# Softmax denominators in attention: the spreading copies from `den_row` to `den_spread` move from the sync queue to the scalar engine's queue

A Trainium2 kernel in raw Bass, reviewed for correctness before it was run.

## The reference

~~~python
import numpy as np
import jax
import jax.numpy as jnp
def _softmax(x, axis=-1):
    return jax.nn.softmax(x, axis=axis)
def _gelu(x):
    return jax.nn.gelu(x, approximate=True)
def _silu(x):
    return jax.nn.silu(x)
def _sigmoid(x):
    return jax.nn.sigmoid(x)
def _layernorm(x, axis=-1, eps=1e-05):
    m = jnp.mean(x, axis=axis, keepdims=True)
    v = jnp.var(x, axis=axis, keepdims=True)
    return (x - m) / jnp.sqrt(v + eps)
def _scatter_add(tgt, idx, src, axis=0):
    return tgt.at[idx].add(src)
def _segment_sum(src, seg, n):
    return jax.ops.segment_sum(src, seg, n)
kernel_name = 'mk_seq_preln_d1_jaxref_r4_92ee07'
def setup_inputs(seed: int=0):
    np.random.seed(seed)
    _w = jnp.asarray
    def _L0_attn_setup():
        import jax, jax.numpy as jnp
        import numpy as np
        B, L, IN_DIM = (4, 512, 256)
        H, D = (16, 64)
        OUT_DIM = 256
        key = jax.random.key(seed)
        k1, k2, k3 = jax.random.split(key, 3)
        inputs = jax.random.normal(k1, (B, L, IN_DIM), dtype=jnp.float32)
        W_qkv = jax.random.normal(k2, (IN_DIM, 3 * H * D), dtype=jnp.float32) * IN_DIM ** (-0.5)
        W_out = jax.random.normal(k3, (H * D, OUT_DIM), dtype=jnp.float32) * (H * D) ** (-0.5)
        return {'inputs': inputs, 'W_qkv': W_qkv, 'W_out': W_out}
    _L0_attn_in = _L0_attn_setup()
    def _L0_ffn_setup():
        import jax, jax.numpy as jnp
        import numpy as np
        ALPHA = 1.0
        key = jax.random.key(seed)
        ks = jax.random.split(key, 7)
        B, S, IN, OUT = (8, 2048, 256, 256)
        RANK, DDIM, UDIM = (4, 100, 50)
        return {'hidden_states': jax.random.normal(ks[0], (B, S, IN), dtype=jnp.float32), 'W': jax.random.normal(ks[1], (OUT, IN), dtype=jnp.float32) * 0.02, 'b': jax.random.normal(ks[2], (OUT,), dtype=jnp.float32) * 0.02, 'lora_down': jax.random.normal(ks[3], (RANK, DDIM), dtype=jnp.float32) * 0.1, 'lora_up': jax.random.normal(ks[4], (UDIM, RANK), dtype=jnp.float32) * 0.1, 'down_aux': jax.random.normal(ks[5], (DDIM, IN), dtype=jnp.float32) * 0.03, 'up_aux': jax.random.normal(ks[6], (OUT, UDIM), dtype=jnp.float32) * 0.03}
    _L0_ffn_in = _L0_ffn_setup()
    _d = {'L0_attn_inputs': _L0_attn_in['inputs'], 'L0_attn_W_qkv': _L0_attn_in['W_qkv'], 'L0_attn_W_out': _L0_attn_in['W_out'], 'L0_ffn_W': _L0_ffn_in['W'], 'L0_ffn_b': _L0_ffn_in['b'], 'L0_ffn_lora_down': _L0_ffn_in['lora_down'], 'L0_ffn_lora_up': _L0_ffn_in['lora_up'], 'L0_ffn_down_aux': _L0_ffn_in['down_aux'], 'L0_ffn_up_aux': _L0_ffn_in['up_aux']}
    _x0 = _d['L0_attn_inputs']
    _d['L0_attn_inputs'] = jax.random.normal(jax.random.fold_in(jax.random.key(seed), 1), (2, 2048, 256), dtype=_x0.dtype)
    del _x0
    return _d
def reference(L0_attn_inputs, L0_attn_W_qkv, L0_attn_W_out, L0_ffn_W, L0_ffn_b, L0_ffn_lora_down, L0_ffn_lora_up, L0_ffn_down_aux, L0_ffn_up_aux):
    def _L0_attn_ref(inputs, W_qkv, W_out):
        import jax, jax.numpy as jnp
        import numpy as np
        B, L, IN_DIM = (4, 512, 256)
        H, D = (16, 64)
        OUT_DIM = 256
        b, l, _ = inputs.shape
        qkv = inputs @ W_qkv
        q, k, v = jnp.split(qkv, 3, axis=-1)
        q = q.reshape(b, l, H, D)
        k = k.reshape(b, l, H, D)
        v = v.reshape(b, l, H, D)
        score = jnp.einsum('bihd,bjhd->bijh', q, k) / D ** 0.5
        mask = jnp.tril(jnp.ones((l, l), dtype=score.dtype))[None, :, :, None]
        masked_score = score * mask + 1e+30 * (mask - 1.0)
        wmat = jax.nn.softmax(masked_score, axis=2)
        out = jnp.einsum('bijh,bjhd->bihd', wmat, v).reshape(b, l, H * D)
        return out @ W_out
    def _L0_ffn_ref(hidden_states, W, b, lora_down, lora_up, down_aux, up_aux):
        import jax, jax.numpy as jnp
        import numpy as np
        ALPHA = 1.0
        lilora_weight = up_aux @ (lora_up @ (lora_down @ down_aux))
        base = jnp.einsum('bsi,oi->bso', hidden_states, W) + b
        delta = jnp.einsum('bsi,oi->bso', hidden_states, lilora_weight)
        return base + ALPHA * delta
    x = L0_attn_inputs
    x = x + _L0_attn_ref(_layernorm(x, axis=-1), L0_attn_W_qkv, L0_attn_W_out)
    x = x + _L0_ffn_ref(_layernorm(x, axis=-1), L0_ffn_W, L0_ffn_b, L0_ffn_lora_down, L0_ffn_lora_up, L0_ffn_down_aux, L0_ffn_up_aux)
    return x
_drawn_inputs = setup_inputs
def setup_inputs(seed=0):
    import zlib
    import numpy as np
    out = dict(_drawn_inputs(seed))
    spreads = {}
    factors = {'L0_ffn_b': 2.939,
     'L0_ffn_lora_down': 3.004,
     'L0_ffn_lora_up': 3.341,
     'L0_ffn_down_aux': 3.105,
     'L0_ffn_up_aux': 3.089}
    for name, (base, spread) in spreads.items():
        noise = np.random.default_rng([zlib.crc32(name.encode()), seed]).standard_normal(out[name].shape)
        drawn = base * np.exp(spread * noise) if base else spread * noise
        out[name] = jnp.asarray(drawn.astype(out[name].dtype))
    for name, factor in factors.items():
        out[name] = (out[name] * factor).astype(out[name].dtype)
    return out
~~~

## The kernel before

This version passed the check below.

Parts that the change does not touch are left out, as marked.

~~~python
from contextlib import ExitStack
import concourse.bass as bass
from concourse import mybir
P = 128
F32 = mybir.dt.float32
F32R = mybir.dt.float32r
BF16 = mybir.dt.bfloat16
ALU = mybir.AluOpType
ACT = mybir.ActivationFunctionType
AX = mybir.AxisListType
HEADS = 16
TILE = 512
NB = TILE // P
EPS = 1e-5
STAGES = 3
DEN = TILE // 2
LOADS = 2
PARTS = 4
LOWEST = -3.0e38
def halves(ap):
    return ap.bitcast(F32)
def refined_rstd(nc, dve, chain, at, var_eps, root, rstd, work):
# ... lines 23 to 32 left out
ROOT_LINKS = 5
# ... lines 34 to 37 left out
CONSTANTS = 17
def make_constants(nc, pool, consts, filled):
# ... lines 40 to 49 left out
    H = P // 2
# ... lines 51 to 70 left out
def project_qkv(nc, x, w_qkv, q_t, k_t, v, consts, lead, L):
    tokens, cin = x.shape
    C = cin // P
    hd = w_qkv.shape[1] // 3
    tiles = tokens // TILE
    QK = 2 * hd // P
    VH = hd // TILE
    GROUPS = QK + NB * VH
    BANKS = 4
    W_PARTS = 3 * hd // TILE
    w_cols = lambda p: slice(p * TILE, (p + 1) * TILE)
    HALF = GROUPS // 2
    assert GROUPS % BANKS == 0 and HALF % STAGES == 0 and tiles % 2 == 0 and BANKS % 2 == 0
    D = P // 2
    KB = L // P
    PIECE = L // LOADS
    PIECE_TILES = PIECE // TILE
    head = lambda h: slice(h * D, (h + 1) * D)
    chunks = [(ib, c) for ib in range(KB) for c in range(ib // NB + 1)]
    CH = len(chunks)
    K_GROUP = QK // 2
    LOADED_AT, CAST_AT, CHUNKS_FROM = 14, 6, 11
# ... lines 93 to 100 left out
    TURN_AT = after
    PLACE_AT = (after[0] + 1, 2)
    assert TURN_AT < (tiles - 1, 0) and PIECE_TILES * LOADS < tiles
    ctx = ExitStack()
    with ctx:
        sb = lambda name, shape, dt=F32: ctx.enter_context(nc.sbuf_tensor("a_" + name, shape, dt))
        sem = lambda name: ctx.enter_context(nc.semaphore("a_" + name))
# ... lines 108 to 121 left out
        turned = ctx.enter_context(nc.psum_tensor("a_turned", [P, C, TILE], F32))
        made = ctx.enter_context(nc.psum_tensor("a_made", [P, BANKS, TILE], F32))
        rowwise = ctx.enter_context(nc.psum_tensor("a_rowwise", [P, 2, TILE], F32))
# ... lines 125 to 142 left out
        def sink(T, g):
            if g < QK:
                dst, row = (q_t, g) if g < QK // 2 else (k_t, g - QK // 2)
                return dst[row * P:(row + 1) * P, bass.ds(T * TILE, TILE)]
            nb, half = divmod(g - QK, VH)
            return v[bass.ds(T * TILE + nb * P, P), half * TILE:(half + 1) * TILE]
        with nc.Block() as block:
            @block.sync
# ... lines 151 to 209 left out
            def _(pe):
# ... lines 211 to 218 left out
                def group(T, u, g, first=False):
# ... lines 220 to 224 left out
                    for c in range(C):
                        for a, b in (("hi", "hi"), ("lo", "hi"), ("hi", "lo")):
# ... lines 227 to 230 left out
                            else:
                                nb, half = divmod(g - QK, VH)
                                lhs = xt[:, c, nb * P:(nb + 1) * P]
                                rhs = w[:, c, 2 * hd + half * TILE:2 * hd + (half + 1) * TILE]
                            last = nc.tensor.matmul(out, lhs, rhs, start=(k == 0), stop=(k == 3 * C - 1))
                            k += 1
# ... lines 237 to 318 left out
            def _(dve):
# ... lines 320 to 322 left out
                LINKS = 2 + ROOT_LINKS
# ... lines 324 to 394 left out
            def _(pool):
                make_constants(nc, pool, consts, constants)
                nc.gpsimd.memset(shift[:], 0.0).then_inc(lead["shift_cleared"], 1)
                for p in range(LOADS):
                    for which in range(2):
                        pool.wait_ge(lead["split_hi"], 2 * p + which + 1)
                        for half in range(PIECE_TILES):
                            part = slice(p * PIECE + half * TILE, p * PIECE + (half + 1) * TILE)
                            lo, hi = (q_lo, q_hi) if which else (k_lo, k_hi)
                            nc.gpsimd.tensor_tensor(lo[:, part], raw[:, p, which, half * TILE:(half + 1) * TILE],
                                                    halves(hi[:, part]), ALU.subtract).then_inc(lead["split_lo"], 1)
def plan_chunks(chunks, nb, tiles, first_late):
# ... lines 407 to 431 left out
def attention(nc, q_t, k_t, v, o_t, r_t, w_out, batches, scale, consts, lead, tail):
    hd, tokens = q_t.shape
    L = tokens // batches
    D = hd // HEADS
    assert 2 * D == P and batches == 2
    PAIRS = HEADS // 2
    TI = L // TILE
    KB = L // P
    PIECE = L // LOADS
    units = [(t, j) for t in range(TI) for j in range(NB * (t + 1))]
    U = len(units)
    off_of = lambda t, j: max(0, j - NB * t) * P
    chunks = [(ib, c) for ib in range(KB) for c in range(ib // NB + 1)]
    CH = len(chunks)
    CMAX = KB // NB
    HI_SLOTS = [(0, 1), (2, 3)]
    LO_SLOTS = [3, 8, 9, 10, 11, 20, 21, 22]
    plan = plan_chunks(chunks, NB, TI, PIECE // P)
    order = [k for at in plan for here in at for k in here]
    turn_of = {k: n for n, k in enumerate(order)}
    LAST_CHUNK_PAIR = max(i for i, at in enumerate(plan) if any(at))
    DIAG = NB * TI
    LAST_ITEM = 2 * PAIRS - 1
    RING = 3
    starts = {NB * t * (t + 1) // 2: t for t in range(TI)}
    def late_tile(n, s, previous):
        t = starts.get(s)
        if t is None or (t == 0 and not previous):
            return []
        return [(n, t - 1)] if t else [(n - 1, TI - 1)]
    def ring_uses(following):
        uses = []
        for s in range(0, U, 2):
# ... lines 465 to 468 left out
            if s in starts:
                uses.append(("denom", (starts[s] - 1) % TI))
        return uses
    ring_banks, at = {}, 0
# ... lines 473 to 489 left out
    LATE_FULL = (0, 1, 2, 6)
# ... lines 491 to 518 left out
    AHEAD = 2
    PR = 8
    LOS = 2 * TI
    assert U % PR == 0 and U % 2 == 0 and LOS == len(LO_SLOTS)
    head = lambda h: slice(h * D, (h + 1) * D)
    late_keys = lambda h, side: consts["late_keys"][head(h), side + 1 - h, :]
    early_queries = lambda h, side: consts["early_queries"][head(h), side + 1 - h, :]
    ctx = ExitStack()
    with ctx:
        sb = lambda name, shape, dt=F32: ctx.enter_context(nc.sbuf_tensor("b_" + name, shape, dt))
        ps = lambda name, shape: ctx.enter_context(nc.psum_tensor("b_" + name, shape, F32))
        sem = lambda name: ctx.enter_context(nc.semaphore("b_" + name))
        tail["dve_ops"] = dve_ops
        split = [lead["split"], sb("split1", [P, 4, L], F32R)]
        k_hi, k_lo, q_hi, q_lo = ([split[u][:, i, :] for u in range(2)] for i in range(4))
        shift = [lead["shift"], sb("shift1", [P, L], BF16)]
        v_in = [lead["v_in"], sb("v_in1", [P, KB, P])]
        raw = [lead["raw"][:, i, :, :] for i in range(LOADS)]
        probs = [sb(f"probs{i}", [P, 2, TILE]) for i in range(PR)]
        sum_pool = sb("sum_pool", [P, 2, TILE])
        o_raw, o_norm, recip, sum_dve = tail["o_raw"], tail["o_norm"], tail["recip"], tail["sum_dve"]
        den_row, den_spread, recip_spread = tail["den_row"], tail["den_spread"], tail["recip_spread"]
        KC = hd // P
        parts = [slice(p * KC // PARTS, (p + 1) * KC // PARTS) for p in range(PARTS)]
        wo_halves = [slice(0, KC // 2), slice(KC // 2, KC)]
        WO_SLOTS = (4, 5)
        PART_SLOTS = [12 + 3 * p for p in range(PARTS)]
        part_max, neg_max = lead["part_max"], lead["neg_max"]
        max_high, max_low = lead["max_high"], lead["max_low"]
        scores = [ps(f"scores{i}", [P, 2, TILE]) for i in range(2)]
        ring = ps("ring", [P, RING, TILE])
        o_acc = ps("o_acc", [P, TILE])
        raw_loaded = lead["raw_loaded"]
        v_loaded = [lead["v_loaded"], sem("v_loaded1")]
        shift_cleared = lead["shift_cleared"]
        split_hi, split_lo = lead["split_hi"], lead["split_lo"]
        chunk_made, chunk_reduced = lead["chunk_made"], lead["chunk_reduced"]
        neg_max_ready, max_turned, max_rows_ready = lead["neg_max_ready"], lead["max_turned"], lead["max_rows_ready"]
        max_placed = [lead["max_placed"], sem("max_placed1")]
        scores_made = sem("scores_made")
        exp_done = sem("exp_done")
        pv_done = sem("pv_done")
        pool_added = sem("pool_added")
        o_copied, o_ready, o_stored = tail["o_copied"], tail["o_ready"], tail["o_stored"]
        dve_added, denom_made = tail["dve_added"], tail["denom_made"]
        den_copied, den_moved, inverted = tail["den_copied"], tail["den_moved"], tail["inverted"]
        inverse_stored, recip_loaded = tail["inverse_stored"], tail["recip_loaded"]
        wo_loaded = sem("wo_loaded")
        def split_diff(eng, vec, m, u, i):
            part, which = divmod(i, 2)
            p, half = divmod(part, TI // LOADS)
            cols = slice(part * TILE, (part + 1) * TILE)
            inner = slice(half * TILE, (half + 1) * TILE)
            lo, hi = (q_lo, q_hi) if which else (k_lo, k_hi)
            eng.wait_ge(split_hi, m * 2 * LOADS + 2 * p + which + 1)
            vec.tensor_tensor(lo[u][:, cols], raw[p][:, which, inner], halves(hi[u][:, cols]),
                              ALU.subtract).then_inc(split_lo, 1)
        with nc.Block() as block:
            @block.sync
            def _(sp):
                def load_piece(item, p):
                    pair, b = item
                    cols = slice(b * L + p * PIECE, b * L + (p + 1) * PIECE)
                    for i, src in enumerate((k_t, q_t)):
                        sp.dma_start(raw[p][:, i, :], src[bass.ds(pair * P, P), cols]).then_inc(raw_loaded[p], 16)
                def load_v(item):
                    pair, b = item
                    src = v[b * L:(b + 1) * L, bass.ds(pair * P, P)].rearrange("(j p) c -> p j c", p=P)
                    sp.dma_start(v_in[b][:], src).then_inc(v_loaded[b], 16)
                def store_o(n, item, t):
                    pair, b = item
                    wait_apart(sp, o_ready, n * TI + t + 1 + 2, o_stored, 1)
                    cols = slice(b * L + t * TILE, b * L + (t + 1) * TILE)
                    sp.dma_start(o_t[bass.ds(pair * P, P), cols], o_norm[:]).then_inc(o_stored, 16)
                def invert(n, t):
                    wait_apart(sp, den_copied, n * TI + t + 2, o_stored, 1)
                    for c in range(4):
                        h, half = divmod(c, 2)
                        sp.dma_start(den_spread[half * D:(half + 1) * D, h, :], den_row[c * P // 4:c * P // 4 + 1, :].rearrange(
                            "o (p i) -> o p i", i=NB)).then_inc(den_moved, 16)
                    wait_apart(sp, inverted, n * TI + t + 1, o_stored, 1)
                    sp.dma_start(r_t[t].rearrange("h (p i) -> p h i", i=NB), recip_spread[:]).then_inc(inverse_stored, 16)
                    wait_apart(sp, inverse_stored, (n * TI + t + 1) * 16, o_stored, 1)
                    for h in range(2):
                        sp.dma_start(recip[h * D:(h + 1) * D, :], r_t[t, h:h + 1, :].broadcast_to([D, TILE])
                                     ).then_inc(recip_loaded, 16)
                def load_first_o(first, past):
                    sp.wait_ge(split_lo, LOS * (LAST_ITEM + 1))
                    sp.wait_ge(o_stored, 16 * TI * LAST_ITEM + 1)
                    for p in range(first, past):
                        ks = parts[p]
                        sp.dma_start(tail["o_in"][0][:, ks, :], o_t[ks.start * P:ks.stop * P, 0:TILE].rearrange(
                            "(k p) t -> p k t", p=P)).then_inc(tail["first_loaded"][p], 16)
                def load_second_o():
                    sp.dma_start(tail["o_in"][1][:], o_t[:, TILE:2 * TILE].rearrange("(k p) t -> p k t", p=P)
                                 ).then_inc(tail["o_loaded"][1], 16)
                def place_max(m, u):
                    wait_apart(sp, max_rows_ready, m + 1, shift_cleared, 2)
                    for h in range(2):
                        for i, rows in enumerate((max_high, max_low)):
                            sp.dma_start(shift[u][h * D + i:h * D + i + 1, :].rearrange("o (b i) -> o b i", i=P),
                                         rows[h * KB:(h + 1) * KB, :]).then_inc(max_placed[u], 16)
                def item(pair, u, following, second, previous=True):
                    n = pair * 2 + u
                    nxt = (pair + u, 1 - u)
                    if following:
                        wait_apart(sp, pv_done, n * U + 1 + PR, o_stored, 1)
                        load_v(nxt)
                    if previous:
                        invert(n - 1, TI - 1)
                        store_o(n - 1, (pair - 1 + u, 1 - u), TI - 1)
                    if not following:
                        load_first_o(0, 2)
                    invert(n, 0)
                    store_o(n, (pair, u), 0)
                    for p in range(LOADS):
                        if second:
                            wait_apart(sp, split_lo, (n + 1) * LOS + (p + 1) * (LOS // LOADS), o_stored, 1)
                            load_piece((pair + 1, u), p)
                        if not following:
                            if p == 0:
                                load_first_o(2, PARTS)
                            else:
                                load_second_o()
                        invert(n, p + 1)
                        store_o(n, (pair, u), p + 1)
                    if following:
                        place_max(n + 1, 1 - u)
                sp.sem_inc(o_stored, 1)
                for of_engine in lead["stored"]:
                    for of_stage in of_engine:
                        sp.wait_ge(of_stage, lead["all_stored"])
                sp.dma_start(consts["wo_raw"][:], w_out.rearrange("(k p) n -> p k n", p=P)).then_inc(wo_loaded, 16)
                for n in range(2 * PAIRS):
                    item(n // 2, n % 2, n < LAST_ITEM, n + 1 < LAST_ITEM, n > 0)
            @block.tensor
            def _(pe):
                def score_unit(n, u, s):
                    t, j = units[s]
                    if s == 0:
                        pe.wait_ge(split_lo, n * LOS + LOS)
                        pe.wait_ge(max_placed[u], (n - u) * 32 + 64)
                    pe.wait_ge(exp_done, n * U + s + 1)
                    off = off_of(t, j)
                    lo = min(off, TILE - 2 * P)
                    queries = slice(t * TILE + lo, (t + 1) * TILE)
                    keys = slice(j * P, (j + 1) * P)
                    diagonal = j >= NB * t
                    for h in range(2):
                        nc.tensor.matmul(scores[s % 2][:, h, lo:TILE], consts["first_rows"][head(h), :],
                                         shift[u][head(h), queries], start=True, stop=False)
                    for term, (a, b) in enumerate(((k_hi, q_hi), (k_hi, q_lo), (k_lo, q_hi))):
                        for h in range(2):
                            last = nc.tensor.matmul(scores[s % 2][:, h, lo:TILE], a[u][head(h), keys],
                                                    b[u][head(h), queries], start=False,
# ... lines 674 to 681 left out
                def ring_free(n, before):
                    for (kind, which), i, back in before:
# ... lines 684 to 687 left out
                        else:
                            pe.wait_ge(den_copied, (n + back) * TI + which + 2 - (TI if which == TI - 1 else 0))
                def chunk_products(u, k, rowwise):
                    ib, c = chunks[k]
# ... lines 692 to 714 left out
                def pv_unit(n, u, s):
# ... lines 716 to 719 left out
                    if j == 0:
                        pe.wait_ge(o_copied, n * TI + t + 1)
                    pe.wait_ge(exp_done, n * U + s + 1 + 2)
                    for h in range(2):
                        last = nc.tensor.matmul(o_acc[head(h), off:], v_in[u][:, j, head(h)],
                                                probs[s % PR][:, h, off:], start=(j == 0), stop=(j == NB * t + NB - 1))
                    last.then_inc(pv_done, 1)
                def denominators(n, t, now, before):
                    pe.wait_ge(dve_added, sum_ready[n, t])
                    ring_free(now, before)
                    denom = ring[:, ring_banks["denom", t][0], :]
                    for c in range(4):
                        h, half = divmod(c, 2)
                        cols = slice(half * DEN, (half + 1) * DEN)
                        last = nc.tensor.matmul(denom[c * P // 4:(c + 1) * P // 4, 0:DEN], consts["ones"][:, 0:P // 4],
                                                sum_dve[t % 2][:, h, cols], start=True, stop=True)
                    last.then_inc(denom_made, 1)
                def item(pair, u, following, previous=True):
                    n = pair * 2 + u
                    for s in range(0, U, 2):
                        places = plan[s // 2] if following else ((), (), ())
                        assert s + AHEAD < U or not any(places)
                        for e in range(2):
                            ahead = s + e + AHEAD
                            if ahead < U:
                                for k in places[e]:
                                    chunk(n + 1, 1 - u, k)
                                score_unit(n, u, ahead)
                            elif following:
                                score_unit(n + 1, 1 - u, ahead - U)
                        for k in places[2]:
                            chunk(n + 1, 1 - u, k)
                        if following and s // 2 == LAST_CHUNK_PAIR:
                            turn_max(n + 1)
                        for e in range(2):
                            pv_unit(n, u, s + e)
                        for late in late_tile(n, s, previous):
                            denominators(*late, n, ring_before[following]["denom", late[1]])
                pe.sem_inc(pv_done, PR)
                for s in range(AHEAD):
                    score_unit(0, 0, s)
                for n in range(2 * PAIRS):
                    item(n // 2, n % 2, n < LAST_ITEM, n > 0)
            @block.scalar
            def _(act):
                def split_copy(u, p, which, loads):
                    cols = slice(p * PIECE, (p + 1) * PIECE)
                    if which == 0:
                        act.wait_ge(raw_loaded[p], loads)
                        nc.scalar.copy(k_hi[u][:, cols], raw[p][:, 0, :]).then_inc(split_hi, 1)
                    else:
                        nc.scalar.copy(q_hi[u][:, cols], raw[p][:, 1, :]).then_inc(split_hi, 1)
                def exponentials(n, s):
                    t, j = units[s]
                    off = off_of(t, j)
                    act.wait_ge(scores_made, n * U + s + 1)
                    act.wait_ge(pv_done, n * U + s + 1)
                    if (n, s) >= (0, PR):
                        adder, count = freed[(n, s - PR) if s >= PR else (n - 1, s - PR + U)]
                        act.wait_ge(dve_added if adder == "dve" else pool_added, count)
                    nc.scalar.activation(probs[s % PR][:, :, off:], scores[s % 2][:, :, off:], ACT.Exp,
                                         scale=scale).then_inc(exp_done, 1)
                def copy_o(n, t):
                    slot = [s for s, (a, _) in enumerate(units) if a == t][-1]
                    act.wait_ge(pv_done, n * U + slot + 1 + PR)
                    act.wait_ge(o_ready, n * TI + t + 1)
                    nc.scalar.copy(o_raw[t % 2][:], o_acc[:]).then_inc(o_copied, 1)
                def weights_high(i):
                    ks = wo_halves[i]
                    act.wait_ge(wo_loaded, 16)
                    act.wait_ge(scores_made, LAST_ITEM * U)
                    nc.scalar.copy(tail["wo_hi"][:, ks, :], consts["wo_raw"][:, ks, :]).then_inc(tail["w_hi_ready"], 1)
                def first_high(p):
                    act.wait_ge(tail["first_loaded"][p], 16)
                    act.wait_ge(scores_made, LAST_ITEM * U)
                    nc.scalar.copy(tail["o_hi"][:, parts[p], :], tail["o_in"][0][:, parts[p], :]).then_inc(tail["o_hi_ready"], 1)
                def copy_denominators(n, t):
                    act.wait_ge(denom_made, n * TI + t + 1)
                    act.wait_ge(den_moved, (n * TI + t) * 64 + 1)
                    denom = ring[:, ring_banks["denom", t][0], 0:DEN]
                    nc.scalar.copy(den_row[:], denom).then_inc(den_copied, 1)
                def item(pair, u, following, previous=True):
                    n = pair * 2 + u
                    for s, (t, j) in enumerate(units):
                        if (n, s) == (0, 2):
                            for of_engine in lead["stored"]:
                                for of_stage in of_engine:
                                    act.wait_ge(of_stage, lead["all_stored"])
                        exponentials(n, s)
                        if s == 0 and following:
                            act.wait_ge(scores_made, n * U + 1)
                        for late in late_tile(n, s - 1, previous):
                            copy_o(*late)
                        for late in late_tile(n, s - 3, previous):
                            copy_denominators(*late)
                        if following:
                            for p in range(LOADS):
                                for which in range(2):
                                    if HI_SLOTS[p][which] == s:
                                        split_copy(1 - u, p, which, (n + 2) * 32)
                        else:
                            if s in WO_SLOTS:
                                weights_high(WO_SLOTS.index(s))
                            if s in PART_SLOTS:
                                first_high(PART_SLOTS.index(s))
                act.sem_inc(exp_done, 2)
                act.sem_inc(o_copied, 1)
                act.sem_inc(den_copied, 1)
                act.sem_inc(den_moved, 1)
                for n in range(2 * PAIRS):
                    item(n // 2, n % 2, n < LAST_ITEM, n > 0)
                copy_o(LAST_ITEM, TI - 1)
            @block.vector
            def _(dve):
                def reduce_chunk(m, k, rowwise, turn):
                    ib, c = chunks[k]
                    width = min(TILE, (ib + 1) * P - c * TILE)
                    dve.wait_ge(chunk_made, m * CH + turn + 1)
                    for h in range(2):
                        nc.vector.tensor_reduce(part_max[:, h, ib, c:c + 1], rowwise[h][:, 0:width], AX.X,
                                                ALU.max).then_inc(chunk_reduced, 1)
                def finish_max(m):
                    dve.wait_ge(chunk_reduced, (m + 1) * 2 * CH)
                    nc.vector.tensor_reduce(neg_max[:, 0:2 * KB].rearrange("p (h b) -> p h b", h=2), part_max[:],
                                            AX.X, ALU.max, negate=True).then_inc(neg_max_ready, 1)
                def take_rows(m):
                    dve.wait_ge(max_turned, m + 1)
                    turned = ring[:, ring_banks["turn", 0][0], 0:P]
                    nc.vector.tensor_copy(max_high[:], turned).then_inc(lead["max_high_ready"], 1)
                    dve.wait_ge(lead["max_high_ready"], m + 1)
                    nc.vector.tensor_tensor(max_low[:], turned, max_high[:], ALU.subtract).then_inc(max_rows_ready, 1)
                def add_unit(n, s):
                    t, j = units[s]
                    d = j - NB * t
                    off = max(d, 0) * P
                    if j == first_dve(n, t) and d < 0:
                        return
                    dve.wait_ge(exp_done, n * U + s + 1 + 2)
                    if j == first_dve(n, t) + 1 and first_dve(n, t) < NB * t:
                        nc.vector.tensor_tensor(sum_dve[t % 2][:], probs[(s - 1) % PR][:], probs[s % PR][:],
                                                ALU.add).then_inc(dve_added, 1)
                        return
                    if j == first_dve(n, t) and t == 0:
                        nc.vector.tensor_copy(sum_dve[t % 2][:], probs[s % PR][:]).then_inc(dve_added, 1)
                        return
                    if j == first_dve(n, t):
                        dve.wait_ge(pool_added, pool_done[n, t])
                        nc.vector.tensor_tensor(sum_dve[t % 2][:], sum_pool[:], probs[s % PR][:],
                                                ALU.add).then_inc(dve_added, 1)
                        return
                    dve.wait_ge(dve_added, dve_before[n, s])
                    nc.vector.tensor_tensor(sum_dve[t % 2][:, :, off:], sum_dve[t % 2][:, :, off:], probs[s % PR][:, :, off:],
                                            ALU.add).then_inc(dve_added, 1)
                    if d == NB - 1 and first_dve(n, t) < NB * t:
                        dve.wait_ge(dve_added, dve_before[n, s] + 1)
                        dve.wait_ge(pool_added, pool_done[n, t])
                        nc.vector.tensor_tensor(sum_dve[t % 2][:], sum_dve[t % 2][:], sum_pool[:], ALU.add
# ... lines 877 to 887 left out
                def reciprocals(n, t):
                    dve.wait_ge(den_moved, (n * TI + t + 1) * 64 + 1)
                    nc.vector.reciprocal(recip_spread[:], den_spread[:]).then_inc(inverted, 1)
                def item(pair, u, following, previous=True):
                    n = pair * 2 + u
# ... lines 893 to 913 left out
            def _(pool):
                def normalise(n, t):
                    pool.wait_ge(recip_loaded, (n * TI + t + 1) * 32)
                    pool.wait_ge(o_copied, n * TI + t + 2)
                    pool.wait_ge(o_stored, (n * TI + t) * 16 + 1)
                    nc.gpsimd.tensor_tensor(o_norm[:], o_raw[t % 2][:], recip[:], ALU.mult).then_inc(o_ready, 1)
                def item(pair, u, following, previous=True):
# ... lines 921 to 940 left out
def project_and_ffn(nc, x, o_t, r_t, bias, ffn_weights, out, consts, tail):
# ... lines 942 to 946 left out
    KC = hd // P
    C = cin // P
    tiles = tokens // TILE
    ctx = ExitStack()
    with ctx:
        sb = lambda name, shape, dt=F32: ctx.enter_context(nc.sbuf_tensor("c_" + name, shape, dt))
        sem = lambda name: ctx.enter_context(nc.semaphore("c_" + name))
# ... lines 954 to 979 left out
        y = [ctx.enter_context(nc.psum_tensor(f"c_y{u}", [P, NB, cin], F32)) for u in range(2)]
        turned = ctx.enter_context(nc.psum_tensor("c_turned", [P, C, TILE], F32))
        ffn = ctx.enter_context(nc.psum_tensor("c_ffn", [P, NB, cin], F32))
# ... lines 983 to 1012 left out
        with nc.Block() as block:
            @block.sync
            def _(sp):
# ... lines 1016 to 1036 left out
                def finish_last_o():
                    sp.wait_ge(tail["den_copied"], o_tiles + 1)
                    for c in range(4):
                        h, half = divmod(c, 2)
                        sp.dma_start(tail["den_spread"][half * P // 2:(half + 1) * P // 2, h, :],
                                     tail["den_row"][c * P // 4:c * P // 4 + 1, :].rearrange("o (p i) -> o p i", i=NB)
                                     ).then_inc(tail["den_moved"], 16)
                    sp.wait_ge(tail["inverted"], o_tiles)
                    sp.dma_start(r_t[last_t].rearrange("h (p i) -> p h i", i=NB), tail["recip_spread"][:]
# ... lines 1046 to 1050 left out
                    sp.wait_ge(tail["o_ready"], o_tiles + 2)
                    sp.dma_start(o_t[hd - P:hd, tokens - TILE:tokens], tail["o_norm"][:]).then_inc(tail["o_stored"], 16)
                load_x(0, 0)
                wait_apart(sp, o_lo_ready, PARTS, first_loaded[0], 16)
# ... lines 1055 to 1063 left out
                load_x(2, 0)
                sp.wait_ge(tail["o_stored"], 16 * o_tiles + 1)
                for T in range(1, tiles - 3):
                    step(T, T % 2, True, True, True)
# ... lines 1068 to 1074 left out
            def _(pe):
# ... lines 1076 to 1115 left out
                for c in range(4):
                    h, half = divmod(c, 2)
                    cols = slice(half * DEN, (half + 1) * DEN)
                    last = nc.tensor.matmul(last_denom[c * P // 4:(c + 1) * P // 4, :], consts["ones"][:, 0:P // 4],
                                            tail["sum_dve"][last_t % 2][:, h, cols], start=True, stop=True)
# ... lines 1121 to 1128 left out
                last.then_inc(l_made, 1)
                pe.wait_ge(tail["den_copied"], o_tiles + 1)
                for T in range(1, tiles):
                    step(T, T % 2)
# ... lines 1133 to 1135 left out
            def _(act):
# ... lines 1137 to 1148 left out
                act.wait_ge(tail["denom_made"], o_tiles)
                act.wait_ge(tail["den_moved"], (o_tiles - 1) * 64 + 1)
                nc.scalar.copy(tail["den_row"][:], last_denom).then_inc(tail["den_copied"], 1)
                take_root(0, 0)
                for i in range(halfway - 1):
# ... lines 1154 to 1163 left out
            def _(dve):
                LINKS = 2 + ROOT_LINKS
# ... lines 1166 to 1206 left out
                norm(0, 0, 1)
                dve.wait_ge(tail["den_moved"], o_tiles * 64 + 1)
                nc.vector.reciprocal(tail["recip_spread"][:], tail["den_spread"][:]).then_inc(tail["inverted"], 1)
                for i in range(halfway - 1):
                    low(i * 2 + 2, 0)
# ... lines 1212 to 1220 left out
            def _(pool):
                pool.sem_inc(biased, 2)
                pool.wait_ge(tail["recip_loaded"], o_tiles * 32)
                pool.wait_ge(tail["o_copied"], o_tiles + 1)
                pool.wait_ge(tail["o_stored"], (o_tiles - 1) * 16 + 1)
                nc.gpsimd.tensor_tensor(tail["o_norm"][:], tail["o_raw"][last_t % 2][:], tail["recip"][:], ALU.mult
                                        ).then_inc(tail["o_ready"], 1)
                pool.wait_ge(b_loaded, 16)
                with pool.Fori(0, halfway) as i:
                    for u in range(2):
                        T = i * 2 + u
# ... lines 1232 to 1236 left out
def attend(nc, rows, w_qkv, w_out, bias, ffn_weights, out_rows, drams, batches, length, scale, consts):
    q_t, k_t, v, o_t, r_t = drams
    with ExitStack() as ctx:
        sb = lambda name, shape, dt=F32: ctx.enter_context(nc.sbuf_tensor("f_" + name, shape, dt))
        sem = lambda name: ctx.enter_context(nc.semaphore("f_" + name))
# ... lines 1242 to 1259 left out
        with ExitStack() as later:
            sb = lambda name, shape, dt=F32: later.enter_context(nc.sbuf_tensor("g_" + name, shape, dt))
            sem = lambda name: later.enter_context(nc.semaphore("g_" + name))
            hd, cin = w_out.shape
            KC = hd // P
            tail = {
# ... lines 1266 to 1268 left out
                "recip": sb("recip", [P, TILE]),
                "den_row": sb("den_row", [P, DEN]),
                "den_spread": sb("den_spread", [P, 2, NB]),
                "recip_spread": sb("recip_spread", [P, 2, NB]),
                "o_in": [lead["raw"][:].rearrange("p a b (c t) -> p (a b c) t", t=TILE), sb("o_in1", [P, KC, TILE])],
# ... lines 1274 to 1280 left out
            }
            for name in ("den_copied", "den_moved", "inverted", "inverse_stored", "recip_loaded", "o_ready", "o_stored",
                         "o_copied", "dve_added", "denom_made", "w_hi_ready", "w_lo_ready", "o_hi_ready", "o_lo_ready"):
                tail[name] = sem(name)
            attention(nc, q_t, k_t, v, o_t, r_t, w_out, batches, scale, consts, lead, tail)
            project_and_ffn(nc, rows, o_t, r_t, bias, ffn_weights, out_rows, consts, tail)
def build(nc, x, w_qkv, w_out, w_t, bias, down_t, up_t, down_aux, up_aux_t, out):
# ... lines 1288 to 1292 left out
    q_t = nc.dram_tensor("q_t", [hd, tokens], F32).ap()
    k_t = nc.dram_tensor("k_t", [hd, tokens], F32).ap()
    v = nc.dram_tensor("v", [tokens, hd], F32).ap()
    o_t = nc.dram_tensor("o_t", [hd, tokens], F32).ap()
    r_t = nc.dram_tensor("r_t", [length // TILE, 2, TILE], F32).ap()
    with ExitStack() as ctx:
        sb = lambda name, shape, dt=F32: ctx.enter_context(nc.sbuf_tensor("p_" + name, shape, dt))
# ... lines 1300 to 1310 left out
def kernel(L0_attn_inputs, L0_attn_W_qkv, L0_attn_W_out, L0_ffn_W, L0_ffn_b, L0_ffn_lora_down,
# ... lines 1312 to 1328 left out
    for name, value in given.items():
        value = np.ascontiguousarray(value)
        arrays[f"in_{name}"] = value
        aps.append(nc.dram_tensor(f"in_{name}", value.shape, mybir.dt.from_np(value.dtype), kind="ExternalInput").ap())
    shape = arrays["in_x"].shape
    out = nc.dram_tensor("out", shape, F32, kind="ExternalOutput").ap()
# ... lines 1335 to 1338 left out
~~~

## The change

Each query tile's softmax denominators are copied from PSUM into `den_row`, spread over 128 partitions into `den_spread`, inverted on the vector engine, and sent through DRAM to be broadcast. The change has the scalar engine issue the four spreading DMAs itself, right after its own PSUM copy and a wait on `den_copied`. The sync queue, which runs the inversions and the output stores as one serial chain, then starts at the `inverted` wait. The spread no longer queues behind the previous tile's store.

~~~diff
--- before.py
+++ after.py
@@ -590,13 +590,8 @@
                     wait_apart(sp, o_ready, n * TI + t + 1 + 2, o_stored, 1)
                     cols = slice(b * L + t * TILE, b * L + (t + 1) * TILE)
                     sp.dma_start(o_t[bass.ds(pair * P, P), cols], o_norm[:]).then_inc(o_stored, 16)
                 def invert(n, t):
-                    wait_apart(sp, den_copied, n * TI + t + 2, o_stored, 1)
-                    for c in range(4):
-                        h, half = divmod(c, 2)
-                        sp.dma_start(den_spread[half * D:(half + 1) * D, h, :], den_row[c * P // 4:c * P // 4 + 1, :].rearrange(
-                            "o (p i) -> o p i", i=NB)).then_inc(den_moved, 16)
                     wait_apart(sp, inverted, n * TI + t + 1, o_stored, 1)
                     sp.dma_start(r_t[t].rearrange("h (p i) -> p h i", i=NB), recip_spread[:]).then_inc(inverse_stored, 16)
                     wait_apart(sp, inverse_stored, (n * TI + t + 1) * 16, o_stored, 1)
                     for h in range(2):
@@ -797,8 +792,13 @@
                     act.wait_ge(denom_made, n * TI + t + 1)
                     act.wait_ge(den_moved, (n * TI + t) * 64 + 1)
                     denom = ring[:, ring_banks["denom", t][0], 0:DEN]
                     nc.scalar.copy(den_row[:], denom).then_inc(den_copied, 1)
+                    act.wait_ge(den_copied, n * TI + t + 2)
+                    for c in range(4):
+                        h, half = divmod(c, 2)
+                        act.dma_start(den_spread[half * D:(half + 1) * D, h, :], den_row[c * P // 4:c * P // 4 + 1, :].rearrange(
+                            "o (p i) -> o p i", i=NB)).then_inc(den_moved, 16)
                 def item(pair, u, following, previous=True):
                     n = pair * 2 + u
                     for s, (t, j) in enumerate(units):
                         if (n, s) == (0, 2):
~~~

## The check

The check is the build for the chip, then a run in the instruction-level simulator with its race detector on. The run must end, and the outputs must be finite and agree with the reference within bounds. The ways it can end:

A. it passes
B. a data race: two accesses to the same memory (SBUF, PSUM or DRAM) that nothing orders, a PSUM bank conflict among them
C. a semaphore race: a wait that different increments can meet, or an increment or clear that is not ordered with a wait and can change what the wait sees
D. deadlock or hang: instructions wait on each other for ever, whether the build finds the cycle, the simulator stops, or the run times out
E. NaN or inf turns up in an output or on the way
F. wrong values: finite, but they differ from the reference by more than the check allows
G. a read of memory that was never written or still holds another tile's data, or an access out of bounds
H. the build refuses the kernel: no space, an operand or instruction that the hardware rules do not allow, or a check of the builder such as low-precision accumulation
I. the chip stops the program with an error

## The review, before the run

Write N = n*TI + t for the tile number, with TI = 4.

**Counts.** `den_copied` starts at 1, so after copy N it is N+2, which is the new wait `n * TI + t + 2`. `den_moved` starts at 1 and gains 4×16 per tile. The ACT wait at N*64+1 and the DVE wait at (N+1)*64+1 still match. ACT holds group N+1 until group N has fully landed, so no wait mixes two groups. The last tile is still spread by `finish_last_o` on SP, after SP has waited for tile 62's `inverted`. No missing increment was found.

**Deadlock.** The only new wait on ACT is for its own preceding copy. SP loses a wait. No cycle appears.

**Legality.** Shapes and access patterns are unchanged, and ACT may issue plain HWDGE copies. Dropping `wait_apart` is harmless, since `finish_last_o` already follows a plain `wait_ge` with the same DMA.

**`den_row`.** ACT writes it and the DMAs read it. The write is ordered before the read by the new `den_copied` wait. The read is ordered before the next write by `act.wait_ge(den_moved, (n * TI + t) * 64 + 1)`. Safe.

**`recip`, `r_t`, `o_norm`.** SP still runs `invert` and `store_o` in the same order, so their reuse is covered as before.

**`den_spread`.** The DMAs write it and `reciprocals` reads it. Before, SP waited for `inverted` of N-1 inside `invert(N-1)` before it issued group N, and that closed the write-after-read. ACT never waits on `inverted`. Its `den_moved` wait shows that the previous write landed, not that DVE has read it. Reciprocal N-1 becomes eligible on that same count.

Indirect cover is thin. `copy_o(N)` waits `o_ready >= N+1`; with the initial 2 that reaches only normalise N-2. `denom_made` carries DVE progress up to tile t's last add.

That may suffice for long tiles, but tile 0 has four units. ACT copies the denominators of (n-1, 3) at slot 3 and those of (n, 0) at slot 7. The last add of tile 0 is unit 3, so the reciprocal of (n-1, 3) very likely follows it in DVE order. The probs-slot wait at slot 7 reaches back only to unit 39 of the previous item. In the last item there are no chunk reductions to add another edge.

**`recip_spread`.** This place deserves the least trust. `reciprocals(N)` overwrites it while SP's DMA to `r_t` may still be reading tile N-1's values. DVE waits only on `den_moved`. The old protection was SP program order: `wait_apart(sp, inverse_stored, (n * TI + t + 1) * 16, ...)` in `invert(N-1)` came before the spreads of N, whose landing released reciprocal N. With the spreads on ACT that chain is cut, and only SP waits on `inverse_stored`.

Detours exist but come late. `place_max(n+1)` follows `invert(n, 2)` on SP and reaches ACT and DVE through the next item's scores, so N = (n, 3) is covered. For (n, 0) the detour would be Pool: `normalise(n-1, 3)`, then later pool adds, then `pool_added`. Tile 0 has no pool adds. Tile 1's pool adds use units 4 to 6, probably before that normalise can be scheduled, since two further DMA round trips precede it. Nothing visible then orders the read with the overwrite.

**Timing and values.** The DMA to `r_t` takes about 2 µs and a unit about 1 µs, so the overlap may never corrupt a value in the run. The detector needs only the missing order. The hidden DVE and Pool `item` bodies could still contain a covering order, but both buffers would need one on every tile.

Chances: A 8%, B 85%, C 2%, D 1%, E 0.5%, F 2%, G 0.5%, H 1%, I 0%.

Forecast: B.

## The result

The version failed with a data race.

~~~text
RaceCondition: Single-core race (core 0)
WRITE(g_recip_spread) without proper synchronization with prior op READ(g_recip_spread) that updates g_inverse_stored to 16, but this WRITE only waited on g_inverse_stored >= 0. The prior op is SDMA packets on HWDGE queue of SP (qSPDynamicHW) engines 0,1,2,3,4,5,6,7,8,9,10,11,12,13,14,15 (#221 on engine 0).
Prior Instruction I-3277 :  SP DMACopy wait:S[g_inverted]>=1 out=[dt.float32@r_t_set:[[4, 128], [512, 2], [1, 4]]] in=[dt.float32@g_recip_spread_set:[[8, 128], [4, 2], [1, 4]]] queue=qSPDynamicHW mode=Copy oob_is_err=True cce_op=AluOpType.bypass single_packet=False ant_dge_precooked=True  update:S[g_inverse_stored]+=16
Current Instruction I-20827 : DVE Reciprocal wait:S[g_den_moved]>=129 out=[dt.float32@g_recip_spread_set:[[8, 128], [1, 8]]] in=[dt.float32@g_den_spread_set:[[8, 128], [1, 8]]]  update:S[g_inverted]++1
~~~

## The repair

A later version passed the same check. Against the failing version:

~~~diff
--- before.py
+++ after.py
@@ -788,18 +788,20 @@
                     act.wait_ge(tail["first_loaded"][p], 16)
                     act.wait_ge(scores_made, LAST_ITEM * U)
                     nc.scalar.copy(tail["o_hi"][:, parts[p], :], tail["o_in"][0][:, parts[p], :]).then_inc(tail["o_hi_ready"], 1)
                 def copy_denominators(n, t):
                     act.wait_ge(denom_made, n * TI + t + 1)
                     act.wait_ge(den_moved, (n * TI + t) * 64 + 1)
                     denom = ring[:, ring_banks["denom", t][0], 0:DEN]
                     nc.scalar.copy(den_row[:], denom).then_inc(den_copied, 1)
                     act.wait_ge(den_copied, n * TI + t + 2)
+                    if n * TI + t:
+                        act.wait_ge(inverted, n * TI + t)
                     for c in range(4):
                         h, half = divmod(c, 2)
                         act.dma_start(den_spread[half * D:(half + 1) * D, h, :], den_row[c * P // 4:c * P // 4 + 1, :].rearrange(
                             "o (p i) -> o p i", i=NB)).then_inc(den_moved, 16)
                 def item(pair, u, following, previous=True):
                     n = pair * 2 + u
                     for s, (t, j) in enumerate(units):
                         if (n, s) == (0, 2):
                             for of_engine in lead["stored"]:
@@ -881,18 +883,20 @@
                     dve.wait_ge(pv_done, LAST_ITEM * U + PR)
                     nc.vector.tensor_tensor(tail["wo_lo"][:, ks, :], consts["wo_raw"][:, ks, :], halves(tail["wo_hi"][:, ks, :]),
                                             ALU.subtract).then_inc(tail["w_lo_ready"], 1)
                 def first_low(p):
                     dve.wait_ge(tail["o_hi_ready"], p + 1)
                     nc.vector.tensor_tensor(tail["o_lo"][:, parts[p], :], tail["o_in"][0][:, parts[p], :],
                                             halves(tail["o_hi"][:, parts[p], :]), ALU.subtract).then_inc(tail["o_lo_ready"], 1)
                 def reciprocals(n, t):
                     dve.wait_ge(den_moved, (n * TI + t + 1) * 64 + 1)
+                    if n * TI + t:
+                        dve.wait_ge(inverse_stored, (n * TI + t) * 16)
                     nc.vector.reciprocal(recip_spread[:], den_spread[:]).then_inc(inverted, 1)
                 def item(pair, u, following, previous=True):
                     n = pair * 2 + u
                     for s, (t, j) in enumerate(units):
                         places = plan[s // 2] if following else ((), (), ())
                         for here in places[1:] if s % 2 else places[:1]:
                             for k in here:
                                 reduce_chunk(n + 1, k, [ring[:, bank, :] for bank in ring_banks["chunk", k]],
                                              turn_of[k])
~~~

## Which parts matter

Each of these was run through the same check:

- only the part of the repair at lines 797 to 797 (from `for c in range(4):`) of the failing version: failed with a data race, as before
- only the part of the repair at lines 890 to 890 (from `nc.vector.reciprocal(recip_spread[:], den_spread[:]).then_inc(inverted`) of the failing version: failed with a data race ("RaceCondition: Single-core race (core 0) / WRITE(g_den_spread) without proper synchronization with prior op READ(g_den_spread) which is DVE instruction #415, but this WRITE is only synchronized with DVE instructions through #412. The current op is SDMA packets on HWDGE queue of Activation (qActDynamicHW) engines 0,1,2,3,4,5,6,7,8,9,10,11,12,13,14,15 (#16 on engine 0). / Prior Instruction I-20954 : DVE Reciprocal wait:S[g_inverse_stored]>=48 out=[dt.float32@g_recip_spread_set:[[8, 128], [1, 8]]] in=[dt.float32@g_den_spread_set:[[8, 128], [1, 8]]]  update:")

## Why

**The fault.** `recip_spread` and `den_spread` are single buffers used again for every tile. Write N = n*TI + t for the tile number, with TI = 4.

Before the change, no wait named their reuse. SP program order supplied it. `invert` for tile N-1 passed `wait_apart(sp, inverted, n * TI + t + 1, o_stored, 1)` and `wait_apart(sp, inverse_stored, (n * TI + t + 1) * 16, o_stored, 1)`. Only afterwards did SP issue the four spreads of tile N. So they could not overwrite `den_spread` before reciprocal N-1 had read it, and their arrival in `den_moved` told DVE that the store of tile N-1 had read `recip_spread`.

The change moved the spreads to ACT. ACT waits there for its own copy (`den_copied`) and for the previous spreads (`den_moved`). It waits for neither `inverted` nor `inverse_stored`. The count in `den_moved` is the same, but these waits no longer put the spreads after reciprocal N-1, and the count no longer carries the store's read.

**The message by arithmetic.** The prior read waits for `S[g_inverted]>=1`, so n*TI + t + 1 = 1 and N = 0. It is SP's copy of `recip_spread` to `r_t`, and it raises `g_inverse_stored` to 16. The current write waits for `S[g_den_moved]>=129`. From (N + 1)*64 + 1 = 129, N = 1. So the reciprocal of tile 1 may overwrite `recip_spread` while the store of tile 0 still reads it. The tool puts DVE's knowledge at `g_inverse_stored >= 0`.

**What the repair does.** Two waits were added, and each closes one buffer.

- `dve.wait_ge(inverse_stored, (n * TI + t) * 16)` before the reciprocal orders the reads of stores 0 to N-1 before the overwrite of `recip_spread`. Store N cannot start before reciprocal N, so only the earlier stores can meet this count.
- `act.wait_ge(inverted, n * TI + t)` before the spreads orders reciprocals 0 to N-1, the readers of `den_spread`, before it is written again.

The runs of parts show that both are needed. With only the ACT wait, the check fails as before. `inverted >= 1` releases both SP's store of tile 0 and ACT's spread of tile 1, so it puts neither before the other.

With only the DVE wait, the first race is gone and `den_spread` fails. The prior reader there waits for `S[g_inverse_stored]>=48`, so N = 3, which is (0, 3). The Activation queue's write knows DVE only through #412, and that reader is #415. The first spread group after tile 3 is that of tile 4, (1, 0). `copy_denominators` runs for these two at slots 3 and 7 of item 1, the closest pair in the schedule. The message does not name the write's tile.

The waits are a cure: they state the order that SP used to give. An added wait cannot remove order, so the `den_spread` race was very probably in the failing version too, behind the first report.

**Not involved.** The `if n * TI + t:` guards only skip a wait for zero. `act.wait_ge(den_copied, n * TI + t + 2)` orders the spreads after ACT's own copy and is right. The last tile needed no repair, because `finish_last_o` issues its spreads on SP after the waits of the earlier `invert` calls.

**Not settled.** Which of the other trips were also unordered is not shown. Whether any value was corrupted is not shown either.

## On a chip

Possibly: the engines and the DMA queues run independently, and by the Trainium skill (DMA: Bandwidth & Descriptors) only the full count of its completion semaphore shows that a transfer has landed, so a late store could send the next tile's reciprocals to `r_t` and scale outputs wrongly. For tiles 0 and 1, ACT's denominator copies stand eight units apart (slots 7 and 15), so a real overlap may be rare. No chip run is shown.

## The review in hindsight

The review was right in letter, buffer and mechanism. The deciding step was to ask what the moved DMAs had guaranteed by their place in SP's program: "The old protection was SP program order", and then "With the spreads on ACT that chain is cut, and only SP waits on `inverse_stored`." The tool's message says the same of `recip_spread`. The second suspicion, `den_spread` between (n-1, 3) and (n, 0), is borne out by the run with only the DVE wait, where the reader is tile 3.

There is one gap in the working. For `recip_spread` the review tested detours for (n, 3) and (n, 0) and built its case on (n, 0). It did not take up (n, 1) or (n, 2) there. The reported write is the reciprocal of tile 1, which is (0, 1). Counting the first two trips would have been simpler: in `reciprocals`, tile 1's reciprocal waits only for `den_moved` at 129, and nothing on the printed path from ACT's copy through the four spreads to that wait touches `inverse_stored`. Earlier waits of ACT and DVE, and the hidden DVE and Pool bodies, would still have had to be allowed for. The review did cover itself by saying that both buffers need a covering order on every tile.

## What to carry to other kernels

When a DMA moves from one engine's queue to another, list every wait that stood before it in the old engine's program, earlier trips included; the move drops each order that held only by that program order. For each single buffer on the path, ask which semaphore tells the next writer that the last reader is finished. A chain through two such buffers may need two waits: here one wait alone left the first race, and the other alone uncovered a second. Matching counts on the moved semaphore do not show that it still carries the same order.
